# A change to a kernel

A Trainium2 kernel in raw Bass. Each change is traced through the code before it is run; then its result is given, and at the end why.

## The inputs

From the reference program:

~~~python
kernel_name = 'mk_gnn_preln_d2_gnn_r8_2c0e8a'
~~~

The reference program's inputs, by name, type and shape:

~~~text
x: float32 [3750, 256]
src: int32 [63750]
dst: int32 [63750]
edge_type_8: int32 [63750]
L0_gnn_conv_weights: float32 [8, 4, 256, 64]
L0_gnn_attn_l: float32 [8, 4, 64]
L0_gnn_attn_r: float32 [8, 4, 64]
L0_gnn_h_bias: float32 [256]
L1_gnn_W_in: float32 [256, 256]
L1_gnn_b_in: float32 [256]
L1_gnn_W_agg: float32 [3, 256, 256]
L1_gnn_W_self: float32 [3, 256, 256]
L1_gnn_b_hid: float32 [3, 256]
L1_gnn_W_out: float32 [256, 256]
L1_gnn_b_out: float32 [256]
~~~

## The kernel

This version passes the check below. Parts that the changes do not touch are left out, as marked.

~~~python
import concourse.bass as bass
from concourse import mybir
from collections import namedtuple
from contextlib import ExitStack, nullcontext
FP32 = mybir.dt.float32
# ... lines 6 to 11 stand in the diff
AX = mybir.AxisListType
P = 128
N, E, F, R, H, D = 3750, 63750, 256, 8, 4, 64
LAYERS = 3
K2 = F // P
NBLK = (N + P - 1) // P
NC = 8
CW = 4 * P
NP = NC * CW
NTAB = (NBLK + 1) * P
RH = R * H
U, G = 12, 3
QT = 4
NQT = U // QT
UH = U * H
TB = U * G
ADDED = U
TURNS = -(-E // (P * TB))
TURNS_SORTED = -(-(E + ADDED * N) // (P * TB))
SUBS = TURNS * G
CT, CR = 7, 4
T = CT * P
NS = T // U
PADSRC = NBLK * P
FE = F + H
RW = FE
BIG = 1e30
EPS = 1e-5
SLOPE = 0.2
WK, CQ = 16, 512
NQ = P // WK
NREAL = -(-N // WK)
NTW = NBLK * P // WK
BLOCK_W = [NREAL * (b + 1) // NBLK - NREAL * b // NBLK for b in range(NBLK)]
ROWS = NTW * WK
TILES, TILES_SORTED = -(-E // P), -(-(E + ADDED * N) // (4 * P)) * 4
DEPTH = 3
RING = 8
GRAIN = 32
BBS = (4, 5, 6, 7)
KEPT_W = 4
EARLY = 10
OUTS = (0, 1, 7)
ERB, CHB = 2, 3
# ... lines 56 to 62 stand in the diff
    def __init__(self, eng, sem, before=0):
        self.eng, self.sem, self.before, self.n = eng, sem, before, 0
    def link(self, ins):
        ins.then_inc(self.sem, 1)
        self.n += 1
        self.eng.wait_ge(self.sem, self.before + self.n)
def gnn_kernel(nc, x, src, dst, etype, conv_w, attn_l, attn_r, h_bias, w_in, b_in, w_agg, w_self,
               b_hid, w_out, b_out, out):
    ctx = ExitStack()
    with ctx:
        gat = ExitStack()
        def kept(name, shape, dt=FP32):
            return ctx.enter_context(nc.sbuf_tensor(name, shape, dt))
        def sb(name, shape, dt=FP32):
            return gat.enter_context(nc.sbuf_tensor(name, shape, dt))
        def dram(name, shape, dt=FP32):
            return nc.dram_tensor(name, shape, dt, kind="Internal").ap()
        names = {}
        phase_sems = []
        def sem(name):
            names[name] = names.get(name, 0) + 1
            s = nc.alloc_semaphore(f"{name}_{names[name]}")
            phase_sems.append(s)
            return s
        passed = nc.alloc_semaphore("passed")
# ... lines 88 to 100 left out
        x1_tab = dram("x1_tab", [NP, F])
        y_tab = dram("y_tab", [NP, F])
        a_tab, res_tab = [dram(a, [ROWS * NQ, CQ], F16) for a in ("a_tab", "res_tab")]
# ... lines 104 to 107 left out
        hT = kept("hT", [P, K2, NP])
        wbuf = kept("wbuf", [P, 4096])
        ident = kept("ident", [P, P])
        ones = kept("ones", [P, P])
        bh_c = kept("bh_c", [P, LAYERS, K2])
        flags_i = kept("flags_i", [1, 4], I32)
        PS = ctx.enter_context(nc.psum_tensor("PS", [P, 8, 512], FP32))
# ... lines 115 to 117 left out
        fidx_i = sb("fidx_i", [P, T + U], I32)
        dstloc = sb("dstloc", [P, T], F16)
        typ_t = sb("typ_t", [P, T], F16)
        code_t, col_t = sb("code_t", [P, T]), sb("col_t", [P, T])
        nodebase, nodeid, dsel = sb("nodebase", [P, NS]), sb("nodeid", [P, NS]), sb("dsel", [P, NS])
        base_i = sb("base_i", [1, NS], I32)
        idx_ring = sb("idx_ring", [P, TB], I32)
        io_i = sb("io_i", [P, P + 1], I32)
        iota_w = sb("iota_w", [P, P])
        iota_p = sb("iota_p", [P, 1])
        iota_c = sb("iota_c", [P, CQ], F16)
        hb_b = sb("hb_b", [P, F])
        bin_c = sb("bin_c", [P, K2])
        bout_b = sb("bout_b", [P, F])
# ... lines 132 to 138 left out
        turns_i = sb("turns_i", [1, 1], I32)
        cuts_i = sb("cuts_i", [1, NC + 1], I32)
# ... lines 141 to 143 left out
        edge_i = sb("edge_i", [1, NTW], I32)
        lo_i = sb("lo_i", [1, NTW], I32)
        past_i = sb("past_i", [1, NTW + 1], I32)
        code = side[:, 0:512].bitcast(F16).rearrange("p (s n) -> p s n", s=RING)
        other = side[:, 512:2560].bitcast(F16).rearrange("p (s n) -> p s n", s=RING)
        counts = side[:, 2560:3584].bitcast(F16).rearrange("p (s n) -> p s n", s=KEPT_W)
        held = {}
        def turns_of(eng):
            return eng.value_load(turns_i[0:1, 0:1], min_val=TURNS, max_val=TURNS_SORTED)
        starts_held = []
        def edge_starts(sp, first, many):
# ... lines 155 to 157 left out
            sp.load(regs, edge_i[0:1, bass.ds(first, many)])
# ... lines 159 to 197 left out
        def window_act(act, w):
            act.wait_ge(built.free, w * DEPTH + (DEPTH + RING))
            wait_past(act, s_stored[w % KEPT_W], w // KEPT_W * 16)
            act.activation(counts[:, w % KEPT_W, :], PS[:, BBS[w % len(BBS)], :], ACT.Copy).then_inc(built.evicted, 1)
        def window_sp(sp, w):
            sp.wait_ge(built.evicted, w + 1)
            sp.dma_start(a_tab[w * P:(w + 1) * P, :], counts[:, w % KEPT_W, :]).then_inc(s_stored[w % KEPT_W], 16)
# ... lines 205 to 216 left out
        def wait_past(eng, s, count):
            if not isinstance(count, int) or count > 0:
                eng.wait_ge(s, count)
        s_io, s_c = sem("iotas"), sem("consts")
        wc = wbuf[:, :].rearrange("p (k n) -> p k n", k=K2)
        x_all = work[:, 0:8192].rearrange("p (b f) -> p b f", b=32)
        s_ld, s_xl, s_at = [nc.alloc_semaphore(a) for a in ("vectors_loaded", "all_x_loaded", "weights_in")]
# ... lines 224 to 229 left out
        raw = [hrow(4 + i).bitcast(I32) for i in range(4)]
        s_pad, s_rl, s_cv = sem("pads_set"), sem("rows_loaded"), sem("rows_converted")
        s_tail = sem("tails_set")
        whole, rest = divmod(E - 3 * P * P, P)
        attn = [side[:, 2048 * i:2048 * (i + 1)] for i in range(2)]
        with nc.Block() as block:
            @block.sync
            def _(sp):
                sp.wait_ge(s_pad, 4)
                for a, buf in zip((dst, dst, src, etype), raw):
                    sp.dma_start(buf[:, 0:3, :], a[0:3 * P * P].rearrange("(c p j) -> p c j", c=3, p=P)
                                 ).then_inc(s_rl, 16)
                    sp.dma_start(buf[0:whole, 3, :], a[3 * P * P:E - rest].rearrange("(p j) -> p j", j=P)
                                 ).then_inc(s_rl, 16)
                    sp.dma_start(buf[whole:whole + 1, 3, 0:rest],
                                 a[E - rest:E].rearrange("(o j) -> o j", o=1)).then_inc(s_rl, 16)
# ... lines 246 to 256 left out
            def _(pool):
                pool.iota(io_i[:, 0:P], pattern=[[1, P]], base=0, channel_multiplier=0).then_inc(s_io, 1)
                pool.iota(io_i[:, P:P + 1], pattern=[[1, 1]], base=0, channel_multiplier=1).then_inc(s_io, 1)
                pool.iota(lists_i[:, 0:CQ], pattern=[[1, CQ]], base=0, channel_multiplier=0).then_inc(s_io, 1)
                pool.iota(lists_i[:, CQ:], pattern=[[P, NTW]], base=0, channel_multiplier=0).then_inc(s_io, 1)
# ... lines 262 to 274 left out
            def _(dve):
                for v, buf in zip((N - 1, -1, PADSRC, 0), raw):
                    dve.memset(buf[:, 3:CR, :], v).then_inc(s_pad, 1)
# ... lines 278 to 287 left out
                dve.wait_ge(s_rl, 48 * 4)
                for buf, to in zip(raw, (key, dstm, srcr, typr)):
                    dve.tensor_copy(to[:, 0:CR, :], buf[:, 0:CR, :]).then_inc(s_cv, 1)
# ... lines 291 to 293 left out
        def tile_ends(flag=None):
            s_fc, s_tp, s_br = sem("ends_picked"), sem("ends_turned"), sem("ends_rowed")
            with nc.Block() as block:
                @block.vector
                def _(dve):
                    with when(dve, flag):
# ... lines 300 to 302 left out
                        for i, to in enumerate((base_r, last_r)):
                            dve.tensor_copy(to[:, 0:512], PS[0:1, 2 * i, :]).then_inc(s_br, 1)
                            dve.tensor_copy(to[:, 512:T], PS[0:1, 2 * i + 1, 0:T - 512]).then_inc(s_br, 1)
                        dve.wait_ge(s_br, 4)
                        dve.sem_inc(passed, 1)
                @block.tensor
                def _(pe):
                    with when(pe, flag):
                        pe.wait_ge(s_fc, 2)
                        for i, c1 in enumerate((first_c, last_c)):
                            for c in range(CT):
                                mm = pe.transpose(PS[0:1, 2 * i + c // 4, (c % 4) * P:(c % 4 + 1) * P],
                                                  c1[:, c:c + 1], ident[:, :])
                        mm.then_inc(s_tp, 1)
        tile_ends()
        s_k, s_ks = sem("check_steps"), sem("check_sum")
# ... lines 319 to 356 left out
        def sort_edges(flag, key_array, other_array):
# ... lines 358 to 367 left out
            s_z, s_l, s_e, s_a, s_pk, s_pp, s_pi, s_cp, s_is, s_sd, s_rl, s_rd = [sem(a) for a in (
                "rows_zeroed", "edges_loaded", "entries_numbered", "sort_steps", "ranks_ready", "offsets_ready",
                "places_ready", "records_picked", "scatters_issued", "all_scattered", "sorted_loaded", "place_steps")]
            s_sc = [nc.alloc_semaphore(f"scattered{i}_{flag}") for i in range(4)]
            STEPS = 8
            with nc.Block() as block:
                @block.sync
                def _(sp):
                    with when(sp, flag):
# ... lines 377 to 385 left out
                        for cc in range(back_whole + 1):
                            k = P if cc < back_whole else back_rest
                            sp.dma_start(back[0:k, cc, :, :].rearrange("p j a -> p (j a)"), rows[cc * P:cc * P + k, :]
                                         ).then_inc(s_rl, 16)
                @block.gpsimd
                def _(pool):
                    with when(pool, flag):
                        pool.iota(entry_i, pattern=[[1, SW]], base=0, channel_multiplier=SW).then_inc(s_e, 1)
                        with pool.Fori(0, SW // 4) as i:
                            for s in range(4):
                                pool.wait_ge(s_cp, i * 8 + 2 * s + 2)
                                pool.sem_inc(s_is, 1)
# ... lines 398 to 402 left out
                        pool.sem_inc(s_sd, 1)
# ... lines 404 to 412 left out
                def _(dve):
                    with when(dve, flag):
                        for v, buf in zip((0, PADSRC, 0), raw_s):
                            dve.memset(buf, v).then_inc(s_z, 1)
# ... lines 417 to 483 left out
        def tile_tables(c0, c1, flag=None):
# ... lines 485 to 493 left out
            with nc.Block() as block:
# ... lines 495 to 541 left out
                def _(pe):
                    with when(pe, flag):
                        pe.matmul(PS[:, 6, 0:NS], ones[0:1, :], base_r[0:1, 0:NS * U:U],
                                  start=True, stop=True).then_inc(s_bb, 1)
                        for i, fr in enumerate(turned):
                            if i >= 2:
                                pe.wait_ge(s_f, (1, 5, 9)[i - 2])
                            for c in range(c0, c1):
                                mm = pe.transpose(PS[:, i, (c - c0) * P:(c - c0 + 1) * P], fr[:, c, :], ident[:, :])
# ... lines 551 to 601 left out
        with nc.Block() as block:
# ... lines 603 to 667 left out
            def _(pe):
# ... lines 669 to 676 left out
                for c in range(CT):
                    mm = pe.matmul(PS[0:1, 6, 0:NTW], ones[:, 0:1], begun[:, c, :], start=(c == 0),
# ... lines 679 to 738 left out
        with nc.Block() as block:
# ... lines 740 to 795 left out
            def _(pe):
                def halves(c, slot):
                    pe.wait_ge(s_ht, 2 * c + 1)
                    wait_past(pe, s_ee, c - 1)
                    for b in range(4):
                        for k in range(K2):
                            mm = pe.matmul(PS[:, 4 + slot, b * 2 * RH:(b + 1) * 2 * RH],
# ... lines 803 to 805 left out
                def step(c, slot, first, last):
# ... lines 807 to 809 left out
                    for b in range(4):
                        for k in range(K2):
                            mm = pe.transpose(PS[:, 2 * slot + k, b * P:(b + 1) * P],
# ... lines 813 to 848 left out
        BOUND = PS[:, 5:7, :]
# ... lines 850 to 872 left out
        EXT = FE
# ... lines 874 to 899 left out
        s_xl = [sem(f"x_loaded{i}") for i in range(2)]
# ... lines 901 to 926 left out
        with nc.Block() as block:
# ... lines 928 to 957 left out
            def _(act):
# ... lines 959 to 1021 left out
                def rest(c):
                    act.wait_ge(s_wi, c + 1)
                    for f in range(K2):
                        act.activation(k2(h0)[:, f, :], BOUND[:, f, :], ACT.Identity, bias=bin_c[:, f:f + 1]
                                       ).then_inc(s_h0, 1)
                    for f in range(K2):
                        act.activation(hT[:, f, c * CW:(c + 1) * CW], BOUND[:, f, :], ACT.Identity,
                                       bias=bin_c[:, f:f + 1]).then_inc(s_h0, 1)
                    act.wait_ge(s_t3, c + 1)
                    act.activation(mid.rearrange("p (j n) -> p j n", j=2), BOUND, ACT.Copy).then_inc(s_tb, 1)
                def part(c):
# ... lines 1033 to 1049 left out
            def _(pe):
                pe.wait_ge(s_in, 7)
                w = 0
                for b in range(NBLK):
                    for cc in range(4):
# ... lines 1055 to 1060 left out
                        for k in range(K2):
                            mm = pe.matmul(PS[:, cc, :], hT[:, k, b * P:(b + 1) * P], wc[:, k, cc * 512:(cc + 1) * 512],
                                           start=(k == 0), stop=(k == K2 - 1))
                        mm.then_inc(s_fm, 1)
                def er_of(i, j):
# ... lines 1066 to 1069 left out
                    for u in range(U):
                        mm = pe.matmul(PS[:, ERB, u * RH:(u + 1) * RH], onehotT[:, u * P:(u + 1) * P], er_win[:, :],
# ... lines 1072 to 1102 left out
                def quarter_sum(i, j, q):
# ... lines 1104 to 1111 left out
                    for u in range(QT):
                        t = q * QT + u
                        mm = pe.matmul(PS[:, OUTS[j], 0:EXT], onehot[:, t, :], ring[:, j * U + t, 0:EXT],
                                       start=(t == 0), stop=(t == U - 1), skip_group_check=True)
                    mm.then_inc(s_gat, 1)
                def step(i, j, last=False):
# ... lines 1118 to 1130 left out
                    pe.matmul(PS[0:1, OUTS[j], 0:EXT], ones[0:1, 0:1], carried[:, 0:EXT], start=False, stop=True,
                              skip_group_check=True).then_inc(s_grp, 1)
# ... lines 1133 to 1136 left out
                def part(c):
# ... lines 1138 to 1142 left out
                    for b in range(4):
                        for k in range(K2):
                            mm = pe.transpose(BOUND[:, k, b * P:(b + 1) * P], hn[:, b, k * P:(k + 1) * P], ident[:, :])
# ... lines 1146 to 1148 left out
                    for f in range(K2):
                        for k in range(K2):
                            mm = pe.matmul(BOUND[:, f, :], win[:, k, f * P:(f + 1) * P], k2(mid)[:, k, :],
# ... lines 1152 to 1154 left out
                    for b in range(4):
                        for k in range(K2):
                            mm = pe.matmul(BOUND[:, b // 2, (b % 2) * F:(b % 2 + 1) * F],
# ... lines 1158 to 1169 left out
                pe.wait_ge(s_fe, 2 * 4 * NBLK)
# ... lines 1171 to 1173 left out
            def _(dve):
                dve.memset(outs[:, :, :], 0.0).then_inc(s_in, 1)
                dve.memset(pad_row[:, 0:F], 0.0).then_inc(s_in, 1)
                dve.memset(pad_row[:, F:FE], -BIG).then_inc(s_in, 1)
# ... lines 1178 to 1181 left out
                dve.sem_inc(built.free, RING)
                dve.sem_inc(built.pair, 1)
                dve.sem_inc(s_gat, NQT)
                for s in (s_er, s_sel, s_ex, s_grp):
                    dve.sem_inc(s, 1)
                dve.sem_inc(s_ev, G)
                dve.sem_inc(s_in, 1)
# ... lines 1189 to 1201 left out
                def select(i, j):
# ... lines 1203 to 1211 left out
                    dve.tensor_reduce(by_head(er_sel[:, j, :]).rearrange("p h t -> p t h"),
                                      tsel[:, :, :, :].rearrange("p u r h -> p u h r"), AX.X, ALU.add).then_inc(s_sel, 1)
# ... lines 1214 to 1247 left out
                def bring(i, j):
# ... lines 1249 to 1253 left out
                    dve.tensor_tensor(carried[:, F:EXT], ROW_PS[:, F:EXT], fac[:, 0:H], ALU.mult).then_inc(s_rs, 1)
                def shift(i, j, now=None):
# ... lines 1256 to 1262 left out
                    dve.tensor_tensor(shifted[:, :], V_PS, top[:, :], ALU.subtract).then_inc(s_c4, 1)
# ... lines 1264 to 1275 left out
                def step(i, j, last=False):
                    nxt, then, far = after(i, j, 1), after(i, j, 2), ahead(i, j)
                    if not isinstance(i, int):
                        dve.tensor_copy(dcol[:, j:j + 1], dsel[:, bass.ds(num(i, j, 1, 0), 1)]).then_inc(s_dc, 1)
# ... lines 1280 to 1300 left out
                def part(c):
# ... lines 1302 to 1304 left out
                    dve.wait_ge(s_xl[c % 2], 32 * (c // 2) + 32)
# ... lines 1306 to 1335 left out
            def _(sp):
                sp.wait_ge(s_in, 7)
                sp.dma_start(feat_tab[PADSRC * R:PADSRC * R + 1, :], pad_row[:, :]).then_inc(s_pr, 16)
                def load_x(c):
                    xc = b4(xb[c % 2])
                    if c == NC - 1:
                        sp.dma_start(xc[:, 0, :], x[c * CW:c * CW + P, :]).then_inc(s_xl[c % 2], 16)
                        sp.dma_start(xc[0:LAST, 1, :], x[c * CW + P:N, :]).then_inc(s_xl[c % 2], 16)
                    else:
                        sp.dma_start(xc, x[c * CW:(c + 1) * CW, :].rearrange("(b p) f -> p b f", p=P)
                                     ).then_inc(s_xl[c % 2], 32)
# ... lines 1347 to 1364 left out
                sp.sem_inc(s_hs, 16 * G)
                sp.sem_inc(s_tb, 1)
                sp.sem_inc(s_st, 16)
# ... lines 1368 to 1371 left out
                def load_dst(i, j):
                    wait_past(sp, s_oT, num(i, j, 1, 0))
                    settle(sp, i)
                    sp.dma_start(dst_b, dst_tab.rearrange("(o c) p j -> o (c p j)", o=1)[
                        :, bass.ds(num(i, j, U * P, 0), U * P)].to_broadcast([P, U * P])).then_inc(s_db, 16)
                def load_er(i, j):
                    sp.wait_ge(s_er, num(i, j, 1, 1))
                    settle(sp, i)
                    sp.dma_start(er_win[:, :], er_tab[bass.ds(base_of(i, j), P), :]).then_inc(s_ew, 16)
                def load_masks(i, j):
# ... lines 1382 to 1384 left out
                    for h in range(H):
                        sp.dma_start(mk[h * U:(h + 1) * U, :], rows[bass.ds(num(i, j, U, 0), U), :]).then_inc(s_mk, 16)
                    sp.dma_start(rm[:, :], rm_tab[bass.ds(num(i, j, 1, 0), 1), :]).then_inc(s_mk, 16)
                def store_group(i, j):
# ... lines 1389 to 1392 left out
                    sp.dma_start(h_tab[bass.ds(base_of(i, j), P), :], outs[:, j, :]).then_inc(s_hs, 16)
# ... lines 1394 to 1413 left out
                sp.wait_ge(s_fm, 4 * NBLK)
                for to, w in ((win, w_in), (wout, w_out)):
                    sp.dma_start(to, w.rearrange("(k p) n -> p k n", p=P)).then_inc(s_w, 16)
# ... lines 1417 to 1449 left out
                with when(sp, 2):
# ... lines 1451 to 1465 left out
                    for s, per in ((s_mk, 16 * (H + 1)), (s_db, 16), (s_ew, 16)):
                        sp.wait_ge(s, n * (G * per) + 2 * per)
                        sp.sem_inc(passed, 1)
# ... lines 1469 to 1471 left out
        again = Build(*[sem(a) for a in ("pair_free", "pair_ready", "window_evicted")])
        s_rt, s_as, s_rs = sem("rest_taken"), sem("counts_stored"), sem("rest_stored")
        REAL = NTW
        past_held = {}
        def pairs_of(eng, w):
            if eng.engine not in past_held:
                past_held[eng.engine] = [eng.alloc_register(f"pairs{j}") for j in range(2)]
            eng.load(past_held[eng.engine], past_i[0:1, bass.ds(w, 2)])
            return [eng.snap(eng.snap(r) & 2047, min_val=0, max_val=T + NTW) for r in past_held[eng.engine]]
        def ring_slot(buf, p):
            return buf[:, bass.ds(p & (RING - 1), 1), :].rearrange("p o n -> p (o n)")
        with nc.Block() as block:
            @block.vector
            def _(dve):
                with when(dve, 1):
                    dve.sem_inc(s_rt, 1)
                    dve.sem_inc(again.free, RING)
                    dve.sem_inc(again.evicted, 1)
                    with dve.Fori(0, REAL) as w:
                        first, upto = pairs_of(dve, w)
                        lo = dve.value_load(lo_i[0:1, bass.ds(w, 1)], min_val=0, max_val=T - 1)
                        with dve.Fori(first, upto) as p:
                            t = (p - first + lo).with_bounds(min_val=0, max_val=T - 1)
                            dve.wait_ge(again.free, p + 1)
                            dve.tensor_scalar(ring_slot(code, p), iota_c[:, 0:P], win_f[:, bass.ds(w, 1)],
                                              code_t[:, bass.ds(t, 1)], ALU.add, ALU.is_equal)
                            dve.tensor_scalar(ring_slot(other, p), iota_c[:, :], col_t[:, bass.ds(t, 1)], None,
# ... lines 1499 to 1501 left out
                        dve.tensor_tensor(counts[:, 1, :], PS[:, BBS[0], :], counts[:, 0, :], ALU.subtract
                                          ).then_inc(s_rt, 1)
            @block.tensor
            def _(pe):
                with when(pe, 1):
                    with pe.Fori(0, REAL) as w:
                        first, upto = pairs_of(pe, w)
                        def pair(p, start):
                            pe.wait_ge(again.pair, p + 1)
                            pe.matmul(PS[:, BBS[0], :], ring_slot(code, p), ring_slot(other, p), start=start, stop=True,
                                      skip_group_check=True).then_inc(again.free, 1)
                        pair(first, True)
                        with pe.If(upto - first - 1 > 0):
                            with pe.Fori(first + 1, upto) as p:
# ... lines 1516 to 1518 left out
                        pe.sem_inc(passed, 1)
            @block.scalar
            def _(act):
                with when(act, 1):
                    with act.Fori(0, REAL) as w:
                        upto = pairs_of(act, w)[1]
                        act.wait_ge(again.free, upto + RING)
                        act.wait_ge(s_as, w * 16 + 16)
                        act.activation(counts[:, 0, :], PS[:, BBS[0], :], ACT.Copy).then_inc(again.evicted, 1)
            @block.sync
            def _(sp):
                with when(sp, 1):
                    sp.sem_inc(s_as, 16)
                    sp.sem_inc(s_rs, 16)
                    with sp.Fori(0, REAL) as w:
                        sp.wait_ge(again.evicted, w + 2)
                        sp.dma_start(a_tab[bass.ds(w * P, P), :], counts[:, 0, :]).then_inc(s_as, 16)
                        sp.wait_ge(s_rt, w + 2)
                        sp.dma_start(res_tab[bass.ds(w * P, P), :], counts[:, 1, :]).then_inc(s_rs, 16)
                    sp.wait_ge(s_as, REAL * 16 + 16)
                    sp.wait_ge(s_rs, REAL * 16 + 16)
        end_phase()
        gat.close()
        NU = LAYERS * NQ
# ... lines 1543 to 1648 stand in the diff
                def self_sum(ug):
                    l, u = divmod(ug, NQ)
                    n = cols_of[u]
                    if ug:
                        pe.wait_ge(s_tf, ug)
                    for f in range(K2):
                        for k in range(K2):
                            mm = pe.matmul(PS[:, 6 + f, 0:n], wse[:, l, k, f * P:(f + 1) * P],
                                           hT[:, k, u * CQ:u * CQ + n], start=(k == 0), stop=(k == K2 - 1))
                    mm.then_inc(s_self, 1)
                def rows(ug):
                    l, u = divmod(ug, NQ)
                    weight = wout if l == LAYERS - 1 else wag[:, l + 1, :, :]
                    pe.wait_ge(s_h, K2 * ug + K2)
                    for b in range(blocks_of[u]):
                        for k in range(K2):
                            mm = pe.matmul(PS[:, 6 + b // 2, (b % 2) * F:(b % 2 + 1) * F],
                                           hT[:, k, u * CQ + b * P:u * CQ + (b + 1) * P], weight[:, k, :],
                                           start=(k == 0), stop=(k == K2 - 1))
                    mm.then_inc(s_rows, 1)
                def block_sum(ug, kb):
# ... lines 1670 to 1686 stand in the diff
                    n = cols_of[ug]
                    pe.wait_ge(s_da, ug + 1)
# ... lines 1689 to 1705 stand in the diff
                    short = u == NQ - 1
                    if ug >= 2:
                        pe.wait_ge(s_mean, ug - 1)
                    for kb in range(NBLK):
                        if kb == NBLK - 1:
                            rest_sum(ug)
# ... lines 1712 to 1718 stand in the diff
                rows(NU - 1)
# ... lines 1720 to 1787 stand in the diff
def kernel(**inputs):
    import numpy as _np
    import concourse.bacc as _bacc
    from concourse import mybir as _mybir
    from concourse.bass_utils import run_bass_kernel_spmd as _run
    nc = _bacc.Bacc("TRN2", target_bir_lowering=False, num_devices=1)
    arrays, args = {}, []
    for name in _INS:
        a = _np.ascontiguousarray(inputs[name])
        arrays[f"in_{name}"] = a
        args.append(nc.dram_tensor(f"in_{name}", a.shape, _mybir.dt.from_np(a.dtype), kind="ExternalInput").ap())
    args.append(nc.dram_tensor("out_0", (N, F), _mybir.dt.float32, kind="ExternalOutput").ap())
    gnn_kernel(nc, *args)
    r = _run(nc, [arrays], core_ids=[0])
    return r.results[0]["out_0"]
~~~

## The check

Each version is built for the chip and then run in the instruction-level simulator with its race detector on. The run must end, and the outputs must be finite and agree with the reference within bounds. A version can fail by a data race, a semaphore race, a deadlock, NaN or inf, wrong values, a read of memory that it has not written, or a refusal by the build. The simulator fills memory that was never written with NaN and refuses most reads of bytes that still belong to an earlier tile.

## Change 1, to the kernel above

~~~diff
--- before.py
+++ after.py
@@ -6,6 +6,8 @@
 BF16 = mybir.dt.bfloat16
 F16 = mybir.dt.float16
 I16 = mybir.dt.int16
+U16 = mybir.dt.uint16
+F32R = mybir.dt.float32r
 I32 = mybir.dt.int32
 ALU = mybir.AluOpType
 ACT = mybir.ActivationFunctionType
@@ -56,7 +58,7 @@
 CHUNK_END = (6, 11, 17, 23, 28, 34, 40, SUBS - 1)
 RM = H * (2 * U + U + 1)
 MW = 3 * P
-KB = 5
+KB = 3
 WLEN = 9604
 Build = namedtuple("Build", "free pair evicted")
 class Chain:
@@ -1543,106 +1545,156 @@
         cols_of = [min(CQ, N - u * CQ) for u in range(NQ)]
         blocks_of = [-(-n // P) for n in cols_of]
         PARTS = NBLK // KB
-        SLOTS = 3
-        y_sb = [kept(f"y_sb{i}", [P, NBLK, 3, F], BF16) for i in range(2)]
-        a_sb = kept("a_sb", [P, SLOTS, KB, CQ], F16)
-        r_sb = kept("r_sb", [P, CQ], F16)
+        A_IN, A_PE = 4, 3
+        TAIL = N - (NBLK - 1) * P
+        y_hi, y_lo = [kept(a, [P, NBLK, F], F32R) for a in ("y_hi", "y_lo")]
+        y_next = kept("y_next", [P, NBLK, F])
+        y_top = kept("y_top", [P, 4, F])
+        a_in = kept("a_in", [P, A_IN, KB, CQ], F16)
+        a_pe = kept("a_pe", [P, A_PE, KB, CQ], F32R)
+        acc = kept("acc", [P, KB, CQ], U16)
+        dsum = kept("dsum", [P, CQ])
         rdeg = kept("rdeg", [P, NQ, CQ])
-        dsum, dpart = [kept(a, [P, CQ]) for a in ("dsum", "dpart")]
-        TAIL = N - (NBLK - 1) * P
-        rows_in = kept("rows_in", [P, 2, KB, F])
         mean = kept("mean", [P, K2, CQ])
-        left = kept("left", [P, 4, F])
+        rest_in = kept("rest_in", [P, CQ], F16)
+        rest_pe = kept("rest_pe", [P, CQ], F32R)
+        y_pick = kept("y_pick", [P, 2, F], F32R)
+        HIGH_BITS = -4096
         SUMS = lambda ug, n: PS[:, 2 * (ug % 3):2 * (ug % 3) + 2, 0:n]
         DEGREES = lambda ug, n: PS[:, 2 * ((ug + 2) % 3), 0:n]
         by_bank = lambda a: a.rearrange("p (j b) f -> p j b f", b=2)
         by_q = lambda tab: tab.rearrange("(r q) c -> q r c", q=NQ)
+        group = lambda buf, g: buf[:, 4 * g:4 * g + blocks_of[g], :]
+        last_part = lambda g: (4 * g + blocks_of[g] - 1) // KB
         def rows_psum(nb):
             return PS[:, 6:6 + nb // 2, :].rearrange("p j (b f) -> p j b f", b=2)
-        (s_dp, s_da, s_dg, s_rg, s_rv, s_yh, s_yr, s_ym, s_y0, s_use, s_mean, s_self, s_sum, s_h, s_rows, s_hi, s_tf,
-         s_mid, s_lo, s_rf, s_rl) = [sem(a) for a in (
-             "counts_reduced", "counts_added", "degrees_summed", "rest_added", "degree_steps", "y0_high", "y0_left",
-             "y0_mid", "y0_split", "a_used", "mean_ready", "self_summed", "layer_summed", "h_ready", "rows_summed",
-             "rows_high", "rows_taken", "rows_mid", "rows_split", "rest_used", "rest_loaded")]
-        s_yl = [sem(f"y0_loaded{i}") for i in range(2)]
-        s_al = [sem(f"a_loaded{i}") for i in range(SLOTS)]
-        s_xl = [sem(f"x1_loaded{i}") for i in range(2)]
+        (s_conv, s_dp, s_da, s_dg, s_rg, s_rv, s_top, s_yh, s_lo, s_use, s_mean, s_self, s_sum, s_h, s_rows, s_tf, s_rc,
+         s_rf, s_rl) = [sem(a) for a in (
+             "a_converted", "counts_added", "degrees_ready", "degrees_summed", "rest_added", "degree_steps", "y_top_ready",
+             "y_high_kept", "y_split", "a_used", "mean_ready", "self_summed", "layer_summed", "h_ready", "rows_summed",
+             "rows_taken", "rest_converted", "rest_used", "rest_loaded")]
+        s_yl = [sem(f"rows_loaded{g}") for g in range(NQ)]
+        s_al = [sem(f"a_loaded{i}") for i in range(A_IN)]
         s_ot = [sem(f"out_stored{i}") for i in range(2)]
         with nc.Block() as block:
             @block.sync
             def _(sp):
                 flag = sp.value_load(flags_i[0:1, 1:2], min_val=0, max_val=1)
-                def load_y(j):
-                    if j >= 2:
-                        sp.wait_ge(s_y0, j - 1)
-                    sp.dma_start(rows_in[:, j % 2, :, :],
-                                 y_tab[j * KB * P:(j + 1) * KB * P, :].rearrange("(k p) f -> p k f", p=P)
-                                 ).then_inc(s_yl[j % 2], 16)
-                def load_a(ug, part):
-                    n, load = cols_of[ug % NQ], ug * PARTS + part
-                    if load >= SLOTS:
-                        sp.wait_ge(s_use, load - SLOTS + 1)
-                        sp.wait_ge(s_dp, min(load - SLOTS + 1, PARTS * NQ))
-                    sp.dma_start(a_sb[:, load % SLOTS, :, 0:n],
-                                 by_q(a_tab)[ug % NQ, part * KB * P:(part + 1) * KB * P, 0:n].rearrange(
-                                     "(k p) c -> p k c", p=P)).then_inc(s_al[load % SLOTS], 16)
-                load_y(0)
-                load_a(0, 0)
-                load_y(1)
+                def load_rows(tab, g):
+                    sp.dma_start(group(y_next, g), tab[g * CQ:g * CQ + blocks_of[g] * P, :].rearrange("(b p) f -> p b f", p=P)
+                                 ).then_inc(s_yl[g], 16)
+                def load_a(load):
+                    ug, part = divmod(load, PARTS)
+                    u, n = ug % NQ, cols_of[ug % NQ]
+                    if load >= A_IN:
+                        sp.wait_ge(s_conv, load - A_IN + 1)
+                        sp.wait_ge(s_dp, min(load - A_IN + 1, PARTS * NQ))
+                    sp.dma_start(a_in[:, load % A_IN, :, 0:n],
+                                 by_q(a_tab)[u, part * KB * P:(part + 1) * KB * P, 0:n].rearrange("(k p) c -> p k c", p=P)
+                                 ).then_inc(s_al[load % A_IN], 16)
+                def store_out(u):
+                    sp.wait_ge(s_tf, NU - NQ + u + 1)
+                    if u < NQ - 1:
+                        sp.dma_start(out[u * CQ:(u + 1) * CQ, :].rearrange("(b p) f -> p b f", p=P), group(y_next, u)
+                                     ).then_inc(s_ot[u % 2], 16)
+                    else:
+                        sp.dma_start(out[u * CQ:u * CQ + P, :], y_next[:, 4 * u, :]).then_inc(s_ot[u % 2], 16)
+                        sp.dma_start(out[u * CQ + P:N, :], y_next[0:N - u * CQ - P, 4 * u + 1, :]).then_inc(s_ot[u % 2], 16)
+                for g in range(A_IN):
+                    load_rows(y_tab, g)
+                    load_a(g)
+                for g in range(A_IN, NQ):
+                    load_rows(y_tab, g)
+                sp.sem_inc(s_rc, 1)
                 sp.sem_inc(s_rf, 1)
                 sp.sem_inc(s_rg, 1)
                 for ug in range(NU):
                     n, u = cols_of[ug % NQ], ug % NQ
                     for part in range(PARTS):
-                        if ug or part:
-                            load_a(ug, part)
-                        if ug == 0 and part < PARTS - 2:
-                            load_y(part + 2)
-                    if ug >= NU - NQ:
-                        if u >= 2:
-                            sp.wait_ge(s_ot[u % 2], u // 2 * 16)
-                        sp.dma_start(rows_in[:, u % 2, 0:blocks_of[u], :],
-                                     x1_tab[u * CQ:u * CQ + blocks_of[u] * P, :].rearrange("(b p) f -> p b f", p=P)
-                                     ).then_inc(s_xl[u % 2], 16)
+                        if ug * PARTS + part >= A_IN:
+                            load_a(ug * PARTS + part)
+                        if ug > NU - NQ and part == PARTS - 1:
+                            store_out(u - 1)
+                    if ug == NU - NQ:
+                        for g in range(NQ):
+                            sp.wait_ge(s_lo, NQ * (LAYERS - 1) + g + 1)
+                            load_rows(x1_tab, g)
                     with sp.If(flag > 0):
                         with sp.Fori(0, NBLK) as kb:
-                            sp.wait_ge(s_rf, kb + (NBLK * ug + 1))
+                            sp.wait_ge(s_rc, kb + (NBLK * ug + 1))
+                            sp.sem_inc(passed, 1)
                             if ug < NQ:
+                                sp.wait_ge(s_rg, kb + (NBLK * ug + 1))
                                 sp.sem_inc(passed, 1)
-                                sp.wait_ge(s_rg, kb + (NBLK * ug + 1))
-                            sp.dma_start(r_sb[:, 0:n], by_q(res_tab)[u, bass.ds(kb * P, P), 0:n]).then_inc(s_rl, 16)
+                            sp.dma_start(rest_in[:, 0:n], by_q(res_tab)[u, bass.ds(kb * P, P), 0:n]).then_inc(s_rl, 16)
+                store_out(NQ - 1)
+                sp.wait_ge(s_ot[0], 16 * NQ // 2)
+                sp.wait_ge(s_ot[1], 16 * NQ // 2 + 16)
             @block.scalar
             def _(act):
-                for j in range(PARTS):
-                    act.wait_ge(s_yl[j % 2], 16 * (j // 2) + 16)
-                    part = y_sb[0][:, j * KB:(j + 1) * KB, :, :]
-                    act.activation(part[:, :, 0, :], rows_in[:, j % 2, :, :], ACT.Copy).then_inc(s_yh, 1)
-                    act.wait_ge(s_yr, j + 1)
-                    act.activation(part[:, :, 1, :], rows_in[:, j % 2, :, :], ACT.Copy).then_inc(s_ym, 1)
-                for ug in range(NU):
+                flag = act.value_load(flags_i[0:1, 1:2], min_val=0, max_val=1)
+                def convert(load):
+                    n = cols_of[load // PARTS % NQ]
+                    act.wait_ge(s_al[load % A_IN], 16 * (load // A_IN) + 16)
+                    if load >= A_PE:
+                        act.wait_ge(s_use, load - A_PE + 1)
+                    act.activation(a_pe[:, load % A_PE, :, 0:n], a_in[:, load % A_IN, :, 0:n], ACT.Copy).then_inc(s_conv, 1)
+                def keep_high(l, g):
+                    act.wait_ge(s_top, NQ * l + g + 1)
+                    act.activation(group(y_hi, g), y_top[:, 0:blocks_of[g], :], ACT.Copy).then_inc(s_yh, 1)
+                def relu(ug):
                     l, u = divmod(ug, NQ)
-                    n, nb = cols_of[u], blocks_of[u]
+                    n = cols_of[u]
                     act.wait_ge(s_sum, ug + 1)
                     for f in range(K2):
                         act.activation(hT[:, f, u * CQ:u * CQ + n], mean[:, f, 0:n], ACT.Relu,
                                        bias=bh_c[:, l, f:f + 1]).then_inc(s_h, 1)
+                def take_rows(ug):
+                    l, u = divmod(ug, NQ)
                     if l < LAYERS - 1:
                         act.wait_ge(s_rows, ug + 1)
-                        to = y_sb[(l + 1) % 2][:, 4 * u:4 * u + nb, :, :]
-                        act.activation(by_bank(to[:, :, 0, :]), rows_psum(nb), ACT.Copy).then_inc(s_hi, 1)
-                        act.wait_ge(s_tf, ug + 1)
-                        act.activation(to[:, :, 1, :], left[:, 0:nb, :], ACT.Copy).then_inc(s_mid, 1)
-                    else:
-                        act.wait_ge(s_tf, ug + 1)
-                        last = rows_in[:, u % 2, :, :]
-                        if u < NQ - 1:
-                            act.dma_start(out[u * CQ:(u + 1) * CQ, :].rearrange("(b p) f -> p b f", p=P), last[:, 0:4, :]
-                                          ).then_inc(s_ot[u % 2], 16)
-                        else:
-                            act.dma_start(out[u * CQ:u * CQ + P, :], last[:, 0, :]).then_inc(s_ot[u % 2], 16)
-                            act.dma_start(out[u * CQ + P:N, :], last[0:N - u * CQ - P, 1, :]).then_inc(s_ot[u % 2], 16)
-                act.wait_ge(s_ot[0], 16 * NQ // 2)
-                act.wait_ge(s_ot[1], 16 * NQ // 2 + 16)
+                        act.activation(by_bank(group(y_next, u)), rows_psum(blocks_of[u]), ACT.Copy).then_inc(s_tf, 1)
+                def rest(ug):
+                    l, u = divmod(ug, NQ)
+                    n = cols_of[u]
+                    with act.If(flag > 0):
+                        with act.Fori(0, NBLK) as kb:
+                            act.wait_ge(s_rl, kb * 16 + (NBLK * ug * 16 + 16))
+                            act.sem_inc(passed, 1)
+                            act.wait_ge(s_rf, kb + (NBLK * ug + 1))
+                            act.sem_inc(passed, 1)
+                            for buf, to in ((y_hi, y_pick[:, 0, :]), (y_lo, y_pick[:, 1, :])):
+                                act.activation(to, buf[:, bass.ds(kb, 1), :].rearrange("p o f -> p (o f)").bitcast(FP32),
+                                               ACT.Copy)
+                            act.activation(rest_pe[:, 0:n], rest_in[:, 0:n], ACT.Copy).then_inc(s_rc, 1)
+                for g in range(A_PE):
+                    keep_high(0, g)
+                    convert(g)
+                for ug in range(NU):
+                    l, u = divmod(ug, NQ)
+                    for part in range(PARTS):
+                        load = ug * PARTS + part
+                        if load >= A_PE:
+                            if load < NQ:
+                                keep_high(0, load)
+                            convert(load)
+                        if ug and part == A_PE:
+                            relu(ug - 1)
+                        if ug and part == (7 if u == NQ - 1 else 5):
+                            take_rows(ug - 1)
+                        done = load - A_PE
+                        if l and u == 0 and done < ug * PARTS:
+                            for g in range(NQ - 1):
+                                if last_part(g) == done - (ug - 1) * PARTS:
+                                    keep_high(l, g)
+                        if l and u == 0 and part == 5:
+                            keep_high(l, NQ - 1)
+                        if l < LAYERS - 1 and u == NQ - 1:
+                            for g in range(NQ - 1):
+                                if last_part(g) == done - ug * PARTS:
+                                    keep_high(l + 1, g)
+                    rest(ug)
+                relu(NU - 1)
             @block.tensor
             def _(pe):
                 flag = pe.value_load(flags_i[0:1, 1:2], min_val=0, max_val=1)
@@ -1670,17 +1722,16 @@
                     l, u = divmod(ug, NQ)
                     n, load = cols_of[u], ug * PARTS + kb // KB
                     if kb % KB == 0:
-                        pe.wait_ge(s_al[load % SLOTS], 16 * (load // SLOTS) + 16)
-                    if u == 0 and l == 0 and kb % KB == 0:
-                        pe.wait_ge(s_y0, kb // KB + 1)
-                    if u == 0 and l > 0 and kb % 4 == 0:
-                        pe.wait_ge(s_lo, NQ * (l - 1) + kb // 4 + 1)
+                        pe.wait_ge(s_conv, load + 1)
+                    if u == 0 and kb % 4 == 0:
+                        pe.wait_ge(s_lo, NQ * l + kb // 4 + 1)
+                        pe.wait_ge(s_yh, NQ * l + kb // 4 + 1)
                     rows_of = P if kb < NBLK - 1 else TAIL
                     for f in range(K2):
-                        for s in range(3):
-                            mm = pe.matmul(SUMS(ug, n)[:, f, :], y_sb[l % 2][0:rows_of, kb, s, f * P:(f + 1) * P],
-                                           a_sb[0:rows_of, load % SLOTS, kb % KB, 0:n], start=(kb == 0 and s == 0),
-                                           stop=(kb == NBLK - 1 and s == 2), skip_group_check=True)
+                        for y in (y_hi, y_lo):
+                            mm = pe.matmul(SUMS(ug, n)[:, f, :], y[0:rows_of, kb, f * P:(f + 1) * P],
+                                           a_pe[0:rows_of, load % A_PE, kb % KB, 0:n], start=(kb == 0 and y is y_hi),
+                                           stop=(kb == NBLK - 1 and y is y_lo), skip_group_check=True)
                     if kb % KB == KB - 1:
                         mm.then_inc(s_use, 1)
                 def degrees(ug):
@@ -1689,17 +1740,14 @@
                     wait_past(pe, s_mean, ug)
                     pe.matmul(DEGREES(ug, n), ones[:, :], dsum[:, 0:n], start=True, stop=True).then_inc(s_dg, 1)
                 def rest_sum(ug):
-                    l, u = divmod(ug, NQ)
-                    n = cols_of[u]
+                    n = cols_of[ug % NQ]
                     with pe.If(flag > 0):
                         with pe.Fori(0, NBLK) as kb:
-                            pe.wait_ge(s_rl, kb * 16 + (NBLK * ug * 16 + 16))
+                            pe.wait_ge(s_rc, kb + (NBLK * ug + 2))
                             for f in range(K2):
-                                for s in range(3):
-                                    mm = pe.matmul(
-                                        SUMS(ug, n)[:, f, :],
-                                        y_sb[l % 2][:, bass.ds(kb, 1), s, f * P:(f + 1) * P].rearrange("p o n -> p (o n)"),
-                                        r_sb[:, 0:n], start=False, stop=True, skip_group_check=True)
+                                for i in range(2):
+                                    mm = pe.matmul(SUMS(ug, n)[:, f, :], y_pick[:, i, f * P:(f + 1) * P], rest_pe[:, 0:n],
+                                                   start=False, stop=True, skip_group_check=True)
                             mm.then_inc(s_rf, 1)
                 for ug in range(NU):
                     u = ug % NQ
@@ -1712,7 +1760,7 @@
                         block_sum(ug, kb)
                         if ug < NQ and kb == NBLK - 1:
                             degrees(ug)
-                        if ug and kb == (16 if short else 7):
+                        if ug and kb == (16 if short else 9):
                             rows(ug - 1)
                         if kb == (NBLK - 2 if short else 24):
                             self_sum(ug)
@@ -1720,68 +1768,88 @@
             @block.vector
             def _(dve):
                 flag = dve.value_load(flags_i[0:1, 1:2], min_val=0, max_val=1)
+                def split(l, g):
+                    nb = blocks_of[g]
+                    if l == 0:
+                        dve.wait_ge(s_yl[g], 16)
+                    else:
+                        dve.wait_ge(s_tf, NQ * (l - 1) + g + 1)
+                        dve.wait_ge(s_use, PARTS * (NQ * l - 1) + last_part(g) + 1)
+                    wait_past(dve, s_yh, NQ * l + g)
+                    wait_past(dve, s_lo, NQ * l + g)
+                    dve.tensor_scalar(y_top[:, 0:nb, :].bitcast(I32), group(y_next, g).bitcast(I32), HIGH_BITS, None,
+                                      ALU.bitwise_and).then_inc(s_top, 1)
+                    dve.wait_ge(s_top, NQ * l + g + 1)
+                    dve.tensor_tensor(group(y_lo, g), group(y_next, g), y_top[:, 0:nb, :], ALU.subtract).then_inc(s_lo, 1)
                 def count_part(ug, part):
                     n, load = cols_of[ug], ug * PARTS + part
-                    dve.wait_ge(s_al[load % SLOTS], 16 * (load // SLOTS) + 16)
+                    dve.wait_ge(s_al[load % A_IN], 16 * (load // A_IN) + 16)
+                    wait_past(dve, s_dp, load)
+                    held = a_in[:, load % A_IN, :, 0:n]
                     if part == 0:
-                        wait_past(dve, s_dg, ug)
-                    to = dpart if part else dsum
-                    dve.tensor_reduce(to[:, 0:n], a_sb[:, load % SLOTS, :, 0:n].rearrange("p k c -> p c k"), AX.X, ALU.add
-                                      ).then_inc(s_dp, 1)
-                    dve.wait_ge(s_dp, load + 1)
-                    if part:
-                        add = dve.tensor_tensor(dsum[:, 0:n], dsum[:, 0:n], dpart[:, 0:n], ALU.add)
-                        add.then_inc(s_rv, 1)
-                        dve.wait_ge(s_rv, ug * (PARTS + 1) + part)
-                    if part == PARTS - 1:
-                        with dve.If(flag > 0):
-                            with dve.Fori(0, NBLK) as kb:
-                                dve.wait_ge(s_rl, kb * 16 + (NBLK * ug * 16 + 16))
-                                dve.sem_inc(passed, 1)
-                                dve.tensor_tensor(dsum[:, 0:n], dsum[:, 0:n], r_sb[:, 0:n], ALU.add).then_inc(s_rg, 1)
-                                dve.wait_ge(s_rg, kb + (NBLK * ug + 2))
-                                dve.sem_inc(passed, 1)
-                        dve.sem_inc(s_da, 1)
-                for j in range(PARTS):
-                    part = y_sb[0][:, j * KB:(j + 1) * KB, :, :]
-                    raw = rows_in[:, j % 2, :, :]
-                    dve.wait_ge(s_yh, j + 1)
-                    dve.tensor_tensor(raw, raw, part[:, :, 0, :], ALU.subtract).then_inc(s_yr, 1)
-                    dve.wait_ge(s_ym, j + 1)
-                    dve.tensor_tensor(part[:, :, 2, :], raw, part[:, :, 1, :], ALU.subtract).then_inc(s_y0, 1)
-                    count_part(0, j)
-                for ug in range(NU):
+                        wait_past(dve, s_rv, 3 * ug - 2)
+                        dve.tensor_copy(acc[:, :, 0:n], held).then_inc(s_dp, 1)
+                    else:
+                        dve.tensor_tensor(acc[:, :, 0:n], acc[:, :, 0:n], held, ALU.add).then_inc(s_dp, 1)
+                def count_end(ug):
+                    n = cols_of[ug]
+                    dve.wait_ge(s_dp, PARTS * (ug + 1))
+                    wait_past(dve, s_dg, ug)
+                    dve.tensor_reduce(dsum[:, 0:n], acc[:, :, 0:n].rearrange("p k c -> p c k"), AX.X, ALU.add).then_inc(s_rv, 1)
+                    dve.wait_ge(s_rv, 3 * ug + 1)
+                    with dve.If(flag > 0):
+                        with dve.Fori(0, NBLK) as kb:
+                            dve.wait_ge(s_rl, kb * 16 + (NBLK * ug * 16 + 16))
+                            dve.sem_inc(passed, 1)
+                            dve.tensor_tensor(dsum[:, 0:n], dsum[:, 0:n], rest_in[:, 0:n], ALU.add).then_inc(s_rg, 1)
+                            dve.wait_ge(s_rg, kb + (NBLK * ug + 2))
+                            dve.sem_inc(passed, 1)
+                    dve.sem_inc(s_da, 1)
+                def total(ug):
                     l, u = divmod(ug, NQ)
-                    n, nb = cols_of[u], blocks_of[u]
+                    n = cols_of[u]
                     if l == 0:
-                        for part in range(1, PARTS if u else 0):
-                            count_part(ug, part)
                         dve.wait_ge(s_dg, ug + 1)
                         dve.tensor_scalar(rdeg[:, u, 0:n], DEGREES(ug, n), 1.0, None, ALU.max).then_inc(s_rv, 1)
-                        dve.wait_ge(s_rv, ug * (PARTS + 1) + PARTS)
+                        dve.wait_ge(s_rv, 3 * ug + 2)
                         dve.reciprocal(rdeg[:, u, 0:n], rdeg[:, u, 0:n]).then_inc(s_rv, 1)
-                        dve.wait_ge(s_rv, ug * (PARTS + 1) + PARTS + 1)
+                        dve.wait_ge(s_rv, 3 * ug + 3)
                     dve.wait_ge(s_use, PARTS * ug + PARTS)
                     dve.tensor_tensor(mean[:, :, 0:n], SUMS(ug, n),
                                       rdeg[:, u, 0:n].unsqueeze(1).to_broadcast([P, K2, n]), ALU.mult).then_inc(s_mean, 1)
                     dve.wait_ge(s_mean, ug + 1)
                     dve.wait_ge(s_self, ug + 1)
                     dve.tensor_tensor(mean[:, :, 0:n], mean[:, :, 0:n], PS[:, 6:8, 0:n], ALU.add).then_inc(s_sum, 1)
-                    if ug + 1 < NQ:
-                        count_part(ug + 1, 0)
-                    if l < LAYERS - 1:
-                        to = y_sb[(l + 1) % 2][:, 4 * u:4 * u + nb, :, :]
-                        dve.wait_ge(s_hi, ug + 1)
-                        dve.tensor_tensor(by_bank(left[:, 0:nb, :]), rows_psum(nb), by_bank(to[:, :, 0, :]), ALU.subtract
-                                          ).then_inc(s_tf, 1)
-                        dve.wait_ge(s_mid, ug + 1)
-                        dve.tensor_tensor(to[:, :, 2, :], left[:, 0:nb, :], to[:, :, 1, :], ALU.subtract
-                                          ).then_inc(s_lo, 1)
-                    else:
-                        dve.wait_ge(s_rows, ug + 1)
-                        dve.wait_ge(s_xl[u % 2], 16 * (u // 2) + 16)
-                        o = by_bank(rows_in[:, u % 2, 0:nb, :])
-                        dve.tensor_tensor(o, rows_psum(nb), o, ALU.add).then_inc(s_tf, 1)
+                def add_rows(ug):
+                    u = ug % NQ
+                    dve.wait_ge(s_rows, ug + 1)
+                    dve.wait_ge(s_yl[u], 32)
+                    o = by_bank(group(y_next, u))
+                    dve.tensor_tensor(o, rows_psum(blocks_of[u]), o, ALU.add).then_inc(s_tf, 1)
+                for g in range(NQ):
+                    split(0, g)
+                    if g < 2:
+                        count_part(0, g)
+                for ug in range(NU):
+                    l, u = divmod(ug, NQ)
+                    if l == 0:
+                        for part in range(2, PARTS):
+                            count_part(ug, part)
+                        count_end(ug)
+                        if ug + 1 < NQ:
+                            for part in range(2):
+                                count_part(ug + 1, part)
+                    if l and u == 0:
+                        split(l, NQ - 1)
+                    if ug > NU - NQ:
+                        add_rows(ug - 1)
+                    if l < LAYERS - 1 and u == NQ - 1:
+                        for g in range(NQ - 2):
+                            split(l + 1, g)
+                    total(ug)
+                    if l < LAYERS - 1 and u == NQ - 1:
+                        split(l + 1, NQ - 2)
+                add_rows(NU - 1)
 _INS = ["x", "src", "dst", "edge_type_8", "L0_gnn_conv_weights", "L0_gnn_attn_l", "L0_gnn_attn_r",
         "L0_gnn_h_bias", "L1_gnn_W_in", "L1_gnn_b_in", "L1_gnn_W_agg", "L1_gnn_W_self", "L1_gnn_b_hid",
         "L1_gnn_W_out", "L1_gnn_b_out"]
~~~

### Trace

**Step 1. Hunks in order.**
- New names `U16`, `F32R`. `KB` goes from 5 to 3, so with `NBLK` = 30 `PARTS` = 10.
- Buffers: `y_sb`, `a_sb`, `r_sb`, `rows_in`, `left`, `dpart` go. `y_hi`, `y_lo`, `a_pe`, `rest_pe`, `y_pick` (F32R), `y_next`, `y_top`, `a_in` (4 slots), `acc` (U16), `rest_in` come.
- Semaphores: 19 names in one tuple, plus `s_yl` (8), `s_al` (4), `s_ot` (2).
- SP: `load_rows`, `load_a`, `store_out`; the output stores move here from ACT.
- ACT: `convert` fp16 to F32R, `keep_high`, `relu`, `take_rows`, `rest`.
- PE: `block_sum` waits `s_conv`, `s_lo`, `s_yh` and makes two passes; `rows` moves to kb 9.
- DVE: `split`, `count_part`, `count_end`, `total`, `add_rows`.

**Step 2. Constants.** `NQ` = 8, `CQ` = 512, `NU` = 24. `cols_of` is 512 for u = 0..6 and 166 for u = 7; `blocks_of` is 4, and 2 for u = 7. `last_part(g) = (4g + blocks_of[g] - 1)//3` gives 1, 2, 3, 5, 6, 7, 9, 9. The tuple has 19 targets and 19 strings, so unpacking works.

**Step 3. Space.** Bytes per partition of the new buffers: `y_hi`, `y_lo`, `y_next` 3 × 30720 = 92160; `y_top` 4096; `a_in` 12288; `a_pe` 18432; `acc` 3072; `dsum` 2048; `rdeg` 16384; `mean` 4096; `rest_in` 1024; `rest_pe` 2048; `y_pick` 2048. The sum is 157696. The printed kept buffers are `hT` 32768, `wbuf` 16384, `ident` and `ones` 1024, `bh_c` 24, `flags_i` 16, which make 50216. The total is 207912. The Trainium skill's page "SBUF — State Buffer" leaves about 208 KiB, 212992 bytes, after the descriptor scratch. It fits with about 4,900 bytes over, as far as the printed lines show; lines 104 to 107 and 115 to 117 are left out.

**Step 4. Operands.** The mask `HIGH_BITS` = 0xFFFFF000 is applied through I32 views on DVE, and the bitwise form passes raw bits. Both `y_hi` and `y_lo` are written as F32R outputs from FP32 inputs, and `a_pe` as an F32R output from fp16, so each matmul pair has one dtype. Counts are non-negative integers, and each U16 lane sums at most about 63750, below 65536. PSUM reads are one per DVE instruction. Nothing illegal is seen here.

**Step 5. Start-up, l = 0.** Could the eight `split(0, g)` before `count_part(0, 2)` stall? `split(0, 7)` waits `s_yh` 7, from `keep_high(0, 6)`, which ACT reaches after `convert(5)`. Load 5 needs `s_conv` 2 and `s_dp` 2; both `count_part(0, 0)` and `(0, 1)` have been issued between the first splits. `convert(5)` needs `s_use` 3, so PE has passed kb 8, which needs groups 0..2 only. Load 6 needs `s_dp` 3, but on ACT only `convert(6)`, after `keep_high(0, 6)`, wants it. It proceeds.

**Step 6. A middle trip, ug = 3.** DVE runs `count_part(3, 2..9)`. Load 39 waits `s_conv` and `s_dp` at 36. ACT's path to `convert(35)` passes `relu(2)` at part 3 (needs `total(2)`, already issued on DVE in ug = 2) and then converts 34 and 35. `convert(35)` comes before `take_rows(2)` in part 5. No `keep_high` stands in ug = 3. `take_rows(2)` waits `rows(2)` at kb 9, whose block needs load 33, converted. This trip runs.

Buffers meanwhile: `mean` is rewritten by `total(3)` after `s_use` 40; PE had waited `s_h` for `rows(2)` at kb 9 before that, so `relu(2)` has read it. `acc` is rewritten by `count_part(4, 0)` behind `s_rv` 10, which is `count_end(3)`: 3·3 + 1. `dsum` waits `s_dg`.

**Step 7. ug = 7, where `keep_high` for layer 1 enters.** Here l = 0 and u = NQ − 1. The ACT lines are
`done = load - A_PE`
`if last_part(g) == done - ug * PARTS: keep_high(l + 1, g)`.
At part 4, load = 74, done = 71, and 71 − 70 = 1 = `last_part(0)`. So in part 4 ACT issues `convert(74)`, then `keep_high(1, 0)`, which does `act.wait_ge(s_top, NQ * l + g + 1)` = 9. Layer 0 gives `s_top` exactly 8. The ninth comes from the `tensor_scalar` in `split(1, 0)` on DVE.

Where does DVE issue `split(1, 0)`? In the ug = 7 iteration, the order is
`for part in range(2, PARTS): count_part(ug, part)`
`count_end(ug)`
and only afterwards `for g in range(NQ - 2): split(l + 1, g)`. So DVE must first finish `count_part(7, 9)`.

**Step 8. Can `count_part(7, 9)` run while ACT stands at `s_top` 9?** It waits `s_al[79 % 4]`= `s_al[3]` ≥ 16·(79//4) + 16 = 320, the twentieth load of slot 3, which is load 79 itself. SP's `load_a(79)` first does `sp.wait_ge(s_conv, load - A_IN + 1)` = 76. `s_conv` counts converts in order, so 76 needs `convert(75)`.

`convert(75)` is issued by ACT in part 5, after the `keep_high(1, 0)` of part 4. At that wait `s_conv` is 75. Load 78 needs `s_conv` 75, so `count_part(7, 8)` can go; load 79 cannot.

The cycle: ACT waits `s_top` 9 from DVE; DVE waits load 79 from SP; SP waits `s_conv` 76 from ACT. Could another increment meet any of the three? `s_top` is incremented only in `split`, `s_conv` only in `convert`, and `s_al[3]` only in `load_a`. Each engine takes its stream in order, so none can skip ahead. It is independent of data and of `flag`.

**Step 9. Does something fail before ug = 7?** The y groups: `split` waits `s_yh` and `s_lo` before reusing `y_top`, and SP reuses `a_in` slots behind `s_conv` and `s_dp`; `a_pe` behind `s_use`. PSUM: `degrees` waits `s_mean`, `self_sum` waits `s_tf`, `rows` waits `s_h`. No unordered access is found.

**Step 10. A further place.** With `flag` > 0, `rest(7)` on ACT would read `y_hi` after `keep_high(1, 0..4)` has replaced groups 0..4, giving mixed layers. That needs `flag` set, which random edges are unlikely to give; the flag's setting lines are left out. The stop in ug = 7 also precedes it.

**Step 11. Weighing.** The cycle of step 8 is met on every schedule, in the last column group of the first layer. The stale residual read of step 10 is conditional and later. The forecast is a hang: ACT in `keep_high(1, 0)`, DVE in `count_part(7, 9)`, SP in `load_a(79)`, with PE then starved at load 75.

Verdict before the run: it deadlocks (chance of passing: 3 in 100).

### Result

The version deadlocked.

~~~text
DeadlockException: Deadlock detected!
simulate(): machine quiescent with 41 timeline(s) still parked — deadlock:
  core 0 I-30741: parked on SemWait { wait: SyncWait { sync_type: semaphore, id: 247, ant_name: Some("a_converted_1"), wait_mode: sem_ge_imm, wait_value: Some(76), wait_reg: None }, receive_overhead_ns: 0 }
  core 0 I-32171: parked on SemWait { wait: SyncWait { sync_type: semaphore, id: 253, ant_name: Some("y_top_ready_1"), wait_mode: sem_ge_imm, wait_value: Some(9), wait_reg: None }, receive_overhead_ns: 8 }
  core 0 I-34555: parked on SemWait { wait: SyncWait { sync_type: semaphore, id: 247, ant_name: Some("a_converted_1"), wait_mode: sem_ge_imm, wait_value: Some(76), wait_reg: None }, receive_overhead_ns: 29 }
[cut]
~~~

## Trying a fix

Step 8 found it: `a_converted_1` 76 is `load_a(79)`'s wait, `y_top_ready_1` 9 is `keep_high(1, 0)`'s. The message is cut. The repair takes layer-ahead `keep_high` calls out of the counting trip, and holds `split` until `rest_sum` is done, which also mends step 10.

~~~diff
--- before.py
+++ after.py
@@ -1566,5 +1566,4 @@
         by_q = lambda tab: tab.rearrange("(r q) c -> q r c", q=NQ)
         group = lambda buf, g: buf[:, 4 * g:4 * g + blocks_of[g], :]
-        last_part = lambda g: (4 * g + blocks_of[g] - 1) // KB
         def rows_psum(nb):
             return PS[:, 6:6 + nb // 2, :].rearrange("p j (b f) -> p j b f", b=2)
@@ -1683,15 +1682,9 @@
                         if ug and part == (7 if u == NQ - 1 else 5):
                             take_rows(ug - 1)
-                        done = load - A_PE
-                        if l and u == 0 and done < ug * PARTS:
-                            for g in range(NQ - 1):
-                                if last_part(g) == done - (ug - 1) * PARTS:
-                                    keep_high(l, g)
+                        if l and u == 0:
+                            for g in range(3 * part, min(3 * part + 3, NQ - 1)):
+                                keep_high(l, g)
                         if l and u == 0 and part == 5:
                             keep_high(l, NQ - 1)
-                        if l < LAYERS - 1 and u == NQ - 1:
-                            for g in range(NQ - 1):
-                                if last_part(g) == done - ug * PARTS:
-                                    keep_high(l + 1, g)
                     rest(ug)
                 relu(NU - 1)
@@ -1775,5 +1768,5 @@
                     else:
                         dve.wait_ge(s_tf, NQ * (l - 1) + g + 1)
-                        dve.wait_ge(s_use, PARTS * (NQ * l - 1) + last_part(g) + 1)
+                        dve.wait_ge(s_use, PARTS * NQ * l)
                     wait_past(dve, s_yh, NQ * l + g)
                     wait_past(dve, s_lo, NQ * l + g)
~~~

In ug 7 ACT now converts through load 79 without DVE, so counting ends and `s_use` reaches 80. In ug 8 groups 0 to 6 are kept by part 2, before `convert(83)` needs PE's first part and before `relu(7)` needs `total(7)`; group 7 stays at part 5. Counts and space do not grow. The risk is a hidden fault in the F32R, U16 or layer-change code that the hang came before. Chance of passing: 77 in 100.

The patched version passed the check.

The run confirms that the hang is gone; it was simulated, not run on a chip. The patch cures it and gives up the overlap of the layer's split with its last sums. "`a_converted_1` 76 is `load_a(79)`'s wait" fits one of two such lines; the other is likely `block_sum` at load 75. "Without DVE" is false: `load_a(79)` still waits `s_dp` 76. Nothing printed shows that `flag` was set.

## Why change 1 failed

The code decides this: a wait can stand in an in-order stream only if its producer does not wait, directly or through other engines, for something later in that stream. Before the change `load_a` waited for PE and DVE alone, and the next layer's rows went to the other `y_sb`, so no load of counts waited directly for a conversion on ACT.

A chip would hang too: no other increment can meet these waits, and the Trainium skill's page "Debugging Trainium Hangs" lists unsatisfiable waits as a cause.

The trace in hindsight. The forecast was right, and steps 7 and 8 decided it.

Step 10 is false in "`rest(7)` on ACT would read `y_hi`". With `flag` > 0, ACT reaches `rest(7)` only after `keep_high(1, 1)`, whose `split(1, 1)` follows `count_end(7)`. That needs a second `s_rl`, which SP gives only after an `s_rc` from `rest(7)`. So it would hang there, even with the first cycle out of the way. The order that step 10 feared does stand in the failing version at `rest(15)`, after `keep_high(2, 0..4)`, though the hang in ug = 7 comes first.

The patched version closes both by its code: no `keep_high` of the next layer stands before `rest(7)` or `rest(15)`, and `split` waits for `s_use` at `PARTS * NQ * l`, which follows `rest_sum` and so the last picks of `rest`.

Step 10's view that the flag stays clear is a guess on left-out lines; step 3's total also rests on them. The pass closes the space doubt.

To carry over. When a ring load waits for a conversion on another in-order engine, check each new wait placed between two conversions: its producer must not stand behind anything that needs the next conversion, such as a wait for the load which that conversion allows.
